# A change to a kernel

A Trainium2 kernel in Tile for eight cores. Each change is traced through the code before it is run; then its result is given, and at the end why.

## The inputs

From the reference program:

~~~python
kernel_name = 'mk_flamingo_gated_d1_seqx_r4_dae9aa'
~~~

The reference program's inputs, by name, type and shape, before any split over the cores:

~~~text
x: bfloat16 [64, 128, 256]
ctx_1024: bfloat16 [64, 128, 256]
mask_BxSxS2_ff1: bfloat16 [64, 128, 128]
g_xattn: bfloat16 [1]
g_ffn: bfloat16 [1]
L0_xattn_Wq: bfloat16 [256, 256]
L0_xattn_bq: bfloat16 [256]
L0_xattn_Wk: bfloat16 [256, 256]
L0_xattn_bk: bfloat16 [256]
L0_xattn_Wv: bfloat16 [256, 256]
L0_xattn_bv: bfloat16 [256]
L0_xattn_Wo: bfloat16 [256, 256]
L0_xattn_bo: bfloat16 [256]
L0_ffn_gate_w: bfloat16 [8, 256]
L0_ffn_w_gate: bfloat16 [8, 1024, 256]
L0_ffn_w_up: bfloat16 [8, 1024, 256]
L0_ffn_w_down: bfloat16 [8, 256, 1024]
~~~

## The kernel

This version passes the check below.

~~~python
import numpy as np
import concourse.bass as bass
import concourse.tile as tile
from concourse import mybir
from concourse.replica_groups import get_cc_xor_peer_info
F32 = mybir.dt.float32
BF = mybir.dt.bfloat16
AF = mybir.ActivationFunctionType
OP = mybir.AluOpType
AX = mybir.AxisListType
ALL8 = ("core_a", "core_b", "hbm")
NB = 8
GB = 4
NG = 2
E = 8
K = 32
def input_shard_spec():
    return {
        "x": (ALL8, None, None),
        "ctx_1024": (ALL8, None, None),
        "mask_BxSxS2_ff1": (ALL8, None, None),
        "L0_ffn_w_gate": (ALL8, None, None),
        "L0_ffn_w_up": (ALL8, None, None),
        "L0_ffn_w_down": (ALL8, None, None),
    }
def _consts():
    c = np.zeros((128, 256), np.float32)
    c[:, 0:128] = np.eye(128)
    p = np.arange(128)
    c[:, 128] = 0.25 * ((p // 16) % 2 == 0)
    c[:, 129] = 0.25 * ((p // 16) % 2 == 1)
    c[:, 130:162] = np.arange(1, 33)[None, :]
    return c
def kernel(tc, ins, outs):
    nc = tc.nc
    PE, DVE, ACT, POOL, SP = nc.tensor, nc.vector, nc.scalar, nc.gpsimd, nc.sync
    groups = [list(range(8))]
    x_in, ctx_in, mask_in = ins["x"], ins["ctx_1024"], ins["mask_BxSxS2_ff1"]
    out = outs[0]
    table = nc.inline_tensor(_consts(), name="ktable")
    with (
        tc.sbuf_pool(name="big", bufs=1) as big,
        tc.sbuf_pool(name="work", bufs=2) as wk,
        tc.psum_pool(name="psA", bufs=4) as psA,
        tc.psum_pool(name="psB", bufs=1) as psB,
    ):
        def t(shape, dt, name):
            return big.tile(shape, dt, name=name)
        early_cm = tc.sbuf_pool(name="early", bufs=1)
        early = early_cm.__enter__()
        def te(shape, dt, name):
            return early.tile(shape, dt, name=name)
        wnat = te([128, 3, 8, 256], BF, "wnat")
        xs = te([128, NB, 256], BF, "xs")
        xnT, cT = {}, {}
        wT = te([128, 4, 2, 256], BF, "wT")
        woT = te([128, 2, 256], BF, "woT")
        cs = te([128, NB, 256], BF, "cs")
        mb = te([128, NB, 128], BF, "mb")
        cst = t([128, 256], F32, "cst")
        wproj = te([128, 4, 2, 256], BF, "wproj")
        gw = t([8, 256], BF, "gw")
        bqk = t([128, 2, 2], BF, "bqk")
        bvT = t([128, 2], BF, "bvT")
        bo_b = t([128, 256], BF, "bo_b")
        gg = t([128, 2], BF, "gg")
        def wload(eng, i):
            nm = ("Wq", "Wk", "Wv", "Wo")[i]
            eng.dma_start(out=wproj[:, i], in_=ins["L0_xattn_" + nm][:, :].rearrange("(n p) d -> p n d", p=128))
        def bload(eng, dst, src, g):
            eng.dma_start(out=dst[:, g * GB:(g + 1) * GB], in_=src[g * GB:(g + 1) * GB].rearrange("b p d -> p b d"))
        def eload(eng, w):
            if w < 2:
                eng.dma_start(out=wnat[:, w], in_=ins[("L0_ffn_w_gate", "L0_ffn_w_up")[w]][0].rearrange("(n p) d -> p n d", p=128))
            else:
                eng.dma_start(out=wnat[:, 2].rearrange("p (a n) d -> p a (n d)", a=2),
                              in_=ins["L0_ffn_w_down"][0].rearrange("(a p) i -> p a i", p=128))
        bload(SP, xs, x_in, 0)
        ACT.dma_start(out=cst[:], in_=table[:, :])
        wload(SP, 1)
        bload(ACT, cs, ctx_in, 0)
        with nc.allow_non_contiguous_dma(reason="small bias columns"):
            SP.dma_start(out=bqk[:, 1], in_=ins["L0_xattn_bk"][:].rearrange("(c p) -> p c", p=128))
            SP.dma_start(out=bqk[:, 0], in_=ins["L0_xattn_bq"][:].rearrange("(c p) -> p c", p=128))
            wload(SP, 0)
            wload(SP, 2)
            SP.dma_start(out=gg[:, 0:1], in_=ins["g_xattn"][:].partition_broadcast(128))
            SP.dma_start(out=gg[:, 1:2], in_=ins["g_ffn"][:].partition_broadcast(128))
            SP.dma_start(out=bvT[:], in_=ins["L0_xattn_bv"][:].rearrange("(c p) -> p c", p=128))
        eload(SP, 0)
        bload(SP, mb, mask_in, 0)
        eload(SP, 1)
        wload(SP, 3)
        SP.dma_start(out=bo_b[:], in_=ins["L0_xattn_bo"][:].partition_broadcast(128))
        bload(SP, xs, x_in, 1)
        bload(SP, cs, ctx_in, 1)
        bload(SP, mb, mask_in, 1)
        eload(SP, 2)
        SP.dma_start(out=gw[:], in_=ins["L0_ffn_gate_w"][:, :])
        order = tc.manual_schedule(engines={mybir.EngineType.DVE, mybir.EngineType.Activation, mybir.EngineType.PE, mybir.EngineType.Pool})
        order.__enter__()
        ident = t([128, 128], BF, "ident")
        identf = cst[:, 0:128]
        sE, sO = cst[:, 128:129], cst[:, 129:130]
        iota = cst[:, 130:162]
        ph = t([128, 8], F32, "ph")
        DVE.memset(ph[:], -0.5)
        va = te([128, NB, 16, 17], BF, "va")
        POOL.memset(va[:, :, :, 16:17], 1.0)
        DVE.tensor_copy(ident[:], cst[:, 0:128])
        warm = t([128, 1], F32, "warm")
        ACT.activation(warm[:], ph[:, 0:1], AF.Exp)
        tg = t([128, 2], F32, "tg")
        bqk_f = t([128, 2, 2], F32, "bqk_f")
        bqE = t([128, 2], F32, "bqE")
        bqO = t([128, 2], F32, "bqO")
        def trps():
            return psB.tile([128, 1024], BF, name="tr", tag="tr", bufs=2)
        def mmps():
            return psB.tile([128, 512], F32, name="mm", tag="mm", bufs=2)
        flip = [0]
        def evac(dst, src):
            flip[0] ^= 1
            if flip[0]:
                DVE.tensor_copy(dst, src)
            else:
                ACT.copy(dst, src)
        def ln(src, dst, tag):
            mv = wk.tile([128, GB, 2], F32, name="mv" + tag)
            for bl in range(GB):
                st = wk.tile([128, 6], F32, name="st" + tag)
                DVE.bn_stats(st[:], src(bl))
                DVE.bn_aggr(mv[:, bl], st[:])
            ve = wk.tile([128, GB], F32, name="ve" + tag)
            DVE.tensor_scalar(ve[:], mv[:, :, 1], 1e-5, None, OP.add)
            rs = wk.tile([128, GB], F32, name="rs" + tag)
            POOL.tensor_tensor(rs[:], ve[:], ph[:, 0:GB], OP.pow)
            for bl in range(GB):
                DVE.tensor_scalar(dst[:, bl], src(bl), mv[:, bl, 0:1], rs[:, bl:bl + 1], OP.subtract, OP.mult)
        xb = t([128, NB, 256], F32, "xb")
        def turn(src, dst, g, copy):
            p = trps()
            for dk in range(2):
                for bl in range(GB):
                    PE.transpose(p[:, dk * 512 + bl * 128: dk * 512 + (bl + 1) * 128], src[:, bl, dk * 128:(dk + 1) * 128], ident[:])
            name = "cT" if dst is cT else "xnT"
            dst[g] = early.tile([128, 2, 512], BF, name=name, tag=name, bufs=1)
            copy(dst[g][:], p[:].rearrange("p (a b) -> p a b", a=2))
        def norm1(g):
            xn = early.tile([128, GB, 256], BF, name="xn1", tag="xn1", bufs=1)
            ln(lambda bl: xs[:, g * GB + bl], xn, "1")
            return xn
        def turn_c(g):
            turn(cs[:, g * GB:(g + 1) * GB], cT, g, ACT.copy)
        qEO = early.tile([128, 2, NB, 2, 128], BF, name="qEO")
        kT = early.tile([128, 2, NB * 128], BF, name="kT")
        def project_k(g):
            sl = slice(g * 512, (g + 1) * 512)
            for c in range(2):
                p = mmps()
                for dk in range(2):
                    PE.matmul(p[:], lhsT=wT[:, 1, dk, c * 128:(c + 1) * 128], rhs=cT[g][:, dk], start=dk == 0, stop=dk == 1)
                ACT.activation(kT[:, c, sl], p[:], AF.Identity, bias=bqk_f[:, 1, c:c + 1])
        def project_q(g):
            sl = slice(g * 512, (g + 1) * 512)
            for c in range(2):
                p = mmps()
                for dk in range(2):
                    PE.matmul(p[:], lhsT=wT[:, 0, dk, c * 128:(c + 1) * 128], rhs=xnT[g][:, dk], start=dk == 0, stop=dk == 1)
                pv = p[:].rearrange("p (b q) -> p b q", b=GB)
                ACT.activation(qEO[:, c, g * GB:(g + 1) * GB, 0], pv, AF.Identity, bias=bqE[:, c:c + 1], scale=sE)
                DVE.tensor_scalar(qEO[:, c, g * GB:(g + 1) * GB, 1], pv, sO, bqO[:, c:c + 1], OP.mult, OP.add)
        def project_v(g):
            for b2 in range(2):
                p = mmps()
                for bb in range(2):
                    b = g * GB + b2 * 2 + bb
                    for dk in range(2):
                        PE.matmul(p[:, bb * 256:(bb + 1) * 256], lhsT=cT[g][:, dk, (b2 * 2 + bb) * 128:(b2 * 2 + bb + 1) * 128], rhs=wT[:, 2, dk], start=dk == 0, stop=dk == 1)
                b = g * GB + b2 * 2
                DVE.tensor_copy(va[:, b:b + 2, :, 0:16], p[:].rearrange("p (b h d) -> p b h d", b=2, h=16))
        def projw(w):
            p = trps()
            for dk in range(2):
                for ot in range(2):
                    PE.transpose(p[:, (dk * 2 + ot) * 128:(dk * 2 + ot + 1) * 128],
                                 wproj[:, w, ot, dk * 128:(dk + 1) * 128], ident[:])
            return p[:, 0:512].rearrange("p (a b) -> p a b", a=2)
        wown = [early.tile([128, 2048], BF, name="wown", tag="wown", bufs=2) for i in range(2)]
        wall = [t([128, 8, 2048], BF, f"wall{i}") for i in range(3)]
        def turn_e(w, dk, copy):
            p = trps()
            for it in range(8):
                PE.transpose(p[:, it * 128:(it + 1) * 128], wnat[:, w, it, dk * 128:(dk + 1) * 128], ident[:])
            copy(wown[w][:, dk * 1024:(dk + 1) * 1024], p[:])
        def turn_d(h, copy):
            p = trps()
            for k4 in range(4):
                for dt in range(2):
                    ik = h * 4 + k4
                    src = wnat[:, 2].rearrange("p (a n) d -> p a (n d)", a=2)[:, dt, ik * 128:(ik + 1) * 128]
                    PE.transpose(p[:, (k4 * 2 + dt) * 128:(k4 * 2 + dt + 1) * 128], src, ident[:])
            copy(wown[2][:, h * 1024:(h + 1) * 1024], p[:])
        xn = norm1(0)
        DVE.tensor_copy(bqk_f[:], bqk[:])
        DVE.tensor_scalar(bqE[:], bqk_f[:, 0], sE, None, OP.mult)
        DVE.tensor_scalar(bqO[:], bqk_f[:, 0], sO, None, OP.mult)
        ACT.copy(wT[:, 1], projw(1))
        turn_c(0)
        ACT.copy(wT[:, 0], projw(0))
        turn(xn, xnT, 0, DVE.tensor_copy)
        project_k(0)
        project_q(0)
        turn_e(0, 0, DVE.tensor_copy)
        turn_e(0, 1, ACT.copy)
        col = tc.collective(replica_groups=groups, shared_outs=[w[:] for w in wall], sems=3)
        cc = col.__enter__()
        incs = []
        def share(i):
            incs.append(cc.remote_dma_broadcast_einops(wall[i][:], wown[i][:], remote_sem=cc.sems[i],
                                                       repeat="R p c -> S p R c"))
        share(0)
        DVE.tensor_copy(wT[:, 2], projw(2))
        project_v(0)
        DVE.tensor_scalar(mb[:, 0:GB], mb[:, 0:GB], 1e9, -1e9, OP.mult, OP.add)
        ACT.activation(tg[:], gg[:], AF.Tanh)
        xinT = [t([128, 2, E, GB * K], BF, f"xinT{g}") for g in range(NG)]
        GT = [t([128, E, 128], BF, f"GT{g}") for g in range(NG)]
        gwT = t([128, 2, 8], BF, "gwT")
        x1 = xb
        rden = t([128, NB, 16], F32, "rden")
        xn2 = [wk.tile([128, GB, 256], BF, name=f"xn2_{g}", bufs=1) for g in range(NG)]
        x2T = [None, None]
        live = {}
        def bias_mm(b, j):
            if j == 0:
                live["S", b] = [psA.tile([128, 512], F32, name="S", tag="S") for _ in range(4)]
            PE.matmul(live["S", b][j][:], lhsT=mb[:, b], rhs=ident[:].unsqueeze(1).to_broadcast([128, 4, 128]), start=True, stop=False)
        def score(b):
            S = live.pop(("S", b))
            for c in range(2):
                for j in range(4):
                    r = slice(32 * j, 32 * j + 32)
                    PE.matmul(S[j][:, c * 256:(c + 1) * 256], lhsT=kT[r, c, b * 128:(b + 1) * 128], rhs=qEO[r, c, b], start=False, stop=c == 1)
            live["pt", b] = pt = early.tile([128, 4, 512], BF, name="pt", tag="pt", bufs=2)
            for j in range(4):
                ACT.activation(pt[:, j], S[j][:], AF.Exp)
        def values(b):
            pt = live.pop(("pt", b))
            o = psB.tile([128, 16, 32], F32, name="mm", tag="mm", bufs=2)
            for j in range(4):
                for c in range(2):
                    for par in range(2):
                        h = 8 * c + 2 * j + par
                        PE.matmul(o[:, h, 0:17], lhsT=pt[:, j, c * 256 + par * 128: c * 256 + (par + 1) * 128], rhs=va[:, b, h], start=True, stop=True)
            DVE.reciprocal(rden[:, b], o[:, :, 16])
            live["at", b] = at = wk.tile([128, 16, 16], BF, name="at")
            DVE.tensor_tensor(at[:], o[:, :, 0:16], rden[:, b].unsqueeze(2).to_broadcast([128, 16, 16]), OP.mult)
        def turn_a(b):
            at = live.pop(("at", b))
            p = trps()
            for dk in range(2):
                PE.transpose(p[:, dk * 128:(dk + 1) * 128], at[:].rearrange("p h d -> p (h d)")[:, dk * 128:(dk + 1) * 128], ident[:])
            live["aT", b] = aT = wk.tile([128, 2, 128], BF, name="aT")
            DVE.tensor_copy(aT[:], p[:, 0:256].rearrange("p (a b) -> p a b", a=2))
        def outproj(b):
            aT = live.pop(("aT", b))
            p = mmps()
            for dk in range(2):
                PE.matmul(p[:, 0:256], lhsT=aT[:, dk], rhs=wT[:, 3, dk], start=dk == 0, stop=dk == 1)
            DVE.tensor_tensor(x1[:, b], p[:, 0:256], xb[:, b], OP.add)
            st = wk.tile([128, 6], F32, name="st2")
            DVE.bn_stats(st[:], x1[:, b])
            mv = wk.tile([128, 2], F32, name="mv2")
            DVE.bn_aggr(mv[:], st[:])
            ve = wk.tile([128, 1], F32, name="ve2")
            DVE.tensor_scalar(ve[:], mv[:, 1:2], 1e-5, None, OP.add)
            rs = wk.tile([128, 1], F32, name="rs2")
            POOL.tensor_tensor(rs[:], ve[:], ph[:, 0:1], OP.pow)
            POOL.tensor_scalar(xn2[b // GB][:, b % GB], x1[:, b], mv[:, 0:1], rs[:], OP.subtract, OP.mult)
        def turn_n(b):
            g, bl = b // GB, b % GB
            if bl == 0:
                x2T[g] = wk.tile([128, 2, GB, 128], BF, name="x2T", bufs=1)
            p = trps()
            for dk in range(2):
                PE.transpose(p[:, dk * 128:(dk + 1) * 128], xn2[g][:, bl, dk * 128:(dk + 1) * 128], ident[:])
            DVE.tensor_copy(x2T[g][:, :, bl], p[:, 0:256].rearrange("p (a b) -> p a b", a=2))
        def route(g):
            pl = mmps()
            for bl in range(GB):
                for dk in range(2):
                    PE.matmul(pl[:, bl * 8:(bl + 1) * 8], lhsT=x2T[g][:, dk, bl], rhs=gwT[:, dk], start=dk == 0, stop=dk == 1)
            lg = pl[:, 0:GB * 8].rearrange("p (b e) -> p b e", b=GB)
            mx = wk.tile([128, GB], F32, name="mx")
            DVE.tensor_reduce(mx[:], lg, AX.X, OP.max)
            df = wk.tile([128, GB, 8], F32, name="df")
            DVE.tensor_tensor(df[:], lg, mx[:].unsqueeze(2).to_broadcast([128, GB, 8]), OP.subtract)
            ex = wk.tile([128, GB, 8], F32, name="ex")
            ACT.activation(ex[:], df[:], AF.Exp)
            yield
            sm = wk.tile([128, GB], F32, name="sm")
            DVE.tensor_reduce(sm[:], ex[:], AX.X, OP.add)
            rsm = wk.tile([128, GB], F32, name="rsm")
            DVE.reciprocal(rsm[:], sm[:])
            af = wk.tile([128, GB, 8], F32, name="af")
            DVE.tensor_tensor(af[:], ex[:], rsm[:].unsqueeze(2).to_broadcast([128, GB, 8]), OP.mult)
            afg = wk.tile([128, GB * 8], BF, name="afg")
            POOL.tensor_scalar(afg[:], af[:].rearrange("p b e -> p (b e)"), tg[:, 1:2], None, OP.mult)
            yield
            pa = mmps()
            PE.transpose(pa[0:32, 0:128], af[:].rearrange("p b e -> p (b e)"), identf)
            w0 = wk.tile([32, 128], F32, name="w0", bufs=1)
            DVE.tensor_copy(w0[:], pa[0:32, 0:128])
            m8 = wk.tile([32, 8], F32, name="m8")
            for r in range(4):
                DVE.max(m8[:], w0[:])
                DVE.match_replace(w0[:], m8[:], w0[:], -1.0)
                if r == 1:
                    yield
            sel = wk.tile([32, 128], F32, name="sel", bufs=1)
            DVE.tensor_scalar(sel[:], w0[:], 0.0, None, OP.is_lt)
            cum = wk.tile([32, 128], F32, name="cum", bufs=1)
            DVE.tensor_tensor_scan(cum[:], cst[0:32, 130:131].to_broadcast([32, 128]), sel[:], 0.0, OP.mult, OP.add)
            pm = wk.tile([32, 128], F32, name="pm", bufs=1)
            DVE.tensor_tensor(pm[:], cum[:], sel[:], OP.mult)
            yield
            pp = mmps()
            PE.transpose(pp[:, 0:32], pm[:], identf[0:32, 0:32])
            pos = wk.tile([128, GB, E], F32, name="pos")
            DVE.tensor_copy(pos[:], pp[:, 0:32].rearrange("p (b e) -> p b e", b=GB))
            P = wk.tile([128, GB, E, K], BF, name="P", bufs=1)
            Gt = wk.tile([128, E, GB, K], BF, name="Gt", bufs=1)
            for bl in range(GB):
                DVE.tensor_tensor(P[:, bl], iota.unsqueeze(1).to_broadcast([128, E, K]), pos[:, bl].unsqueeze(2).to_broadcast([128, E, K]), OP.is_equal)
                POOL.tensor_tensor(Gt[:, :, bl], P[:, bl], afg[:, bl * 8:(bl + 1) * 8].unsqueeze(2).to_broadcast([128, E, K]), OP.mult)
            yield
            for bl in range(GB):
                px = mmps()
                for dk in range(2):
                    PE.matmul(px[:, dk * 256:(dk + 1) * 256], lhsT=xn2[g][:, bl, dk * 128:(dk + 1) * 128], rhs=P[:, bl].rearrange("p e k -> p (e k)"), start=True, stop=True)
                (DVE.tensor_copy, ACT.copy)[bl % 2](xinT[g][:, :, :, bl * K:(bl + 1) * K], px[:].rearrange("p (a e k) -> p a e k", a=2, e=E))
                if bl % 2:
                    yield
            p = trps()
            for e in range(E):
                PE.transpose(p[:, e * 128:(e + 1) * 128], Gt[:, e].rearrange("p b k -> p (b k)"), ident[:])
            ACT.copy(GT[g][:], p[:].rearrange("p (e t) -> p e t", e=E))
            yield
        r0 = None
        for i in range(NB + 3):
            if i < NB:
                bias_mm(i, 0)
                bias_mm(i, 1)
            if 2 <= i <= NB + 1:
                turn_a(i - 2)
            if i < NB:
                bias_mm(i, 2)
                bias_mm(i, 3)
                score(i)
            if 2 <= i <= NB + 1:
                outproj(i - 2)
            if 1 <= i <= NB:
                values(i - 1)
            if i >= 3:
                turn_n(i - 3)
            if i == 0:
                turn_e(1, 0, DVE.tensor_copy)
                turn_e(1, 1, DVE.tensor_copy)
                share(1)
                p3 = projw(3)
                DVE.tensor_copy(woT[:], p3)
                DVE.tensor_scalar(wT[:, 3], p3, tg[:, 0:1], None, OP.mult)
                pb = mmps()
                for dk in range(2):
                    PE.matmul(pb[:, 0:256], lhsT=bvT[:, dk:dk + 1].to_broadcast([128, 128]), rhs=woT[:, dk], start=dk == 0, stop=dk == 1)
                brow = te([128, 256], F32, "brow")
                DVE.tensor_tensor(brow[:], pb[:, 0:256], bo_b[:], OP.add)
                DVE.tensor_scalar(brow[:], brow[:], tg[:, 0:1], None, OP.mult)
                for b in range(GB):
                    POOL.tensor_tensor(xb[:, b], xs[:, b], brow[:], OP.add)
                xn = norm1(1)
                turn_c(1)
            if i == 1:
                project_k(1)
                turn(xn, xnT, 1, DVE.tensor_copy)
            if i == 2:
                project_q(1)
                project_v(1)
                DVE.tensor_scalar(mb[:, GB:], mb[:, GB:], 1e9, -1e9, OP.mult, OP.add)
                for b in range(GB, NB):
                    POOL.tensor_tensor(xb[:, b], xs[:, b], brow[:], OP.add)
            if i == 3:
                wown.append(early.tile([128, 2048], BF, name="wown", tag="wown", bufs=2))
                turn_d(0, DVE.tensor_copy)
                turn_d(1, DVE.tensor_copy)
                share(2)
                for w in range(3):
                    cc.wait_inc(cc.sems[w], incs[w], acquire=[wall[w][:]])
                p = trps()
                for dk in range(2):
                    PE.transpose(p[:, dk * 8:(dk + 1) * 8], gw[:, dk * 128:(dk + 1) * 128], ident[0:8, 0:8])
                DVE.tensor_copy(gwT[:], p[:, 0:16].rearrange("p (a b) -> p a b", a=2))
            if i == 6:
                r0 = route(0)
                next(r0)
            if i > 6:
                next(r0, None)
                if i > 7:
                    next(r0, None)
        for _ in r0:
            pass
        col.__exit__(None, None, None)
        early_cm.__exit__(None, None, None)
        late_cm = tc.sbuf_pool(name="late", bufs=1, reuse_waits="tile")
        late = late_cm.__enter__()
        gath = late.tile([128, 8, NB, 256], BF, name="gath")
        gcol = tc.collective(replica_groups=groups, shared_outs=[gath[:]], sems=NG)
        gc = gcol.__enter__()
        def gate_up(g, e, ig, hT):
            pg = psA.tile([128, 4, 128], F32, name="S", tag="S")
            pu = psA.tile([128, 4, 128], F32, name="S", tag="S")
            for w, pw in ((0, pg), (1, pu)):
                for i4 in range(4):
                    it = ig * 4 + i4
                    for dk in range(2):
                        PE.matmul(pw[:, i4], lhsT=wall[w][:, e, dk * 1024 + it * 128: dk * 1024 + (it + 1) * 128], rhs=xinT[g][:, dk, e], start=dk == 0, stop=dk == 1)
            sg = late.tile([128, 4, 128], BF, name="sg", tag="sg", bufs=2)
            ACT.activation(sg[:], pg[:], AF.Silu)
            DVE.tensor_tensor(hT[:, ig * 4:(ig + 1) * 4], sg[:], pu[:], OP.mult)
        def down(e, hT, xe):
            pd = mmps()
            for ik in range(8):
                PE.matmul(pd[:, 0:256], lhsT=hT[:, ik], rhs=wall[2][:, e, ik * 256:(ik + 1) * 256], start=ik == 0, stop=ik == 7)
            (ACT.copy, DVE.tensor_copy)[e % 2](xe[:, e], pd[:, 0:256])
        def finish(g, xe):
            so = [psB.tile([128, 512], F32, name=n, tag=n, bufs=2) for n in ("mm", "tr", "mm", "tr")]
            for e in range(E):
                for bl in range(GB):
                    r = slice(32 * bl, 32 * bl + 32)
                    PE.matmul(so[bl][:, 0:256], lhsT=GT[g][r, e], rhs=xe[r, e], start=e == 0, stop=e == 7)
            ob = late.tile([128, GB, 256], BF, name=f"ob{g}")
            for bl in range(GB):
                DVE.tensor_tensor(ob[:, bl], so[bl][:, 0:256], x1[:, g * GB + bl], OP.add)
            for arm in tc.SwitchCoreId([mybir.EngineType.Pool, mybir.EngineType.SP]):
                r = arm.logical % 8
                if r:
                    peer = get_cc_xor_peer_info(arm.logical % 128, r, node_id_4=arm.node_id_4)
                    gc.remote_dma(gath[:, r, g * GB:(g + 1) * GB], ob[:], remote_sem=gc.sems[g], pid=peer.peer_pid,
                                  routing_id=peer.peer_routing_id, dma_engine_mask=peer.peer_dma_mask)
                else:
                    gc.wait_entry_barrier(synchronizes=[gath[:]])
                    n = 0
                    for s in range(1, 8):
                        q = get_cc_xor_peer_info((arm.logical % 128) ^ s, s, node_id_4=arm.node_id_4)
                        n += bin(q.peer_dma_mask).count("1")
                    gc.wait_inc(gc.sems[g], n, acquire=[gath[:, :, g * GB:(g + 1) * GB]])
                    for s in range(8):
                        src = ob[:] if s == 0 else gath[:, s, g * GB:(g + 1) * GB]
                        SP.dma_start(out=out[s * NB + g * GB: s * NB + (g + 1) * GB].rearrange("b p d -> p b d"), in_=src)
        xes = [late.tile([128, E, 256], BF, name="xe", tag="xe", bufs=1) for g in range(1)] * 2
        prev = None
        r1 = route(1)
        for k in range(2 * E):
            g, e = divmod(k, E)
            hT = late.tile([128, 8, 128], BF, name="hT", tag="hT", bufs=2)
            gate_up(g, e, 0, hT)
            gate_up(g, e, 1, hT)
            if prev:
                down(*prev)
            if k == E:
                finish(0, xes[0])
            prev = (e, hT, xes[g])
            if g == 0:
                next(r1, None)
        down(*prev)
        finish(1, xes[1])
        gcol.__exit__(None, None, None)
        late_cm.__exit__(None, None, None)
        order.__exit__(None, None, None)
~~~

## The check

Each version is built for the chip and then run in the instruction-level simulator with its race detector on. The run must end, and the outputs must be finite and agree with the reference within bounds. A version can fail by a data race, a semaphore race, a deadlock, NaN or inf, wrong values, a read of memory that it has not written, or a refusal by the build. The simulator fills memory that was never written with NaN and refuses most reads of bytes that still belong to an earlier tile. Tile gives a tile its slot at its first write; tiles of one tag take their slots in the order in which the code first writes them, while other ready work may be reordered; a deadlock over slots is found when the kernel is built. The race detector takes semaphore waits and drains, with what follows from them, as order. Queue order serves between TensorE's matmuls and transposes, except in the row-tile case below; on another engine it does not order a compute instruction's write after an earlier compute instruction's read, whatever the distance. It also counts as data races, when nothing orders them, two engines on one PSUM bank and 32-partition quadrant, reads included; two matmuls from different row tiles of one tiling mode into one bank and quadrant; and two Pool instructions in which different Q7 cores both read or both write the same 16 partitions, the cores being counted from each operand's start partition. A wait on an engine's compute instruction covers its earlier compute instructions. Most reads of SBUF or PSUM bytes last written under another tensor's name are refused, padding included.

## Change 1, to the kernel above

~~~diff
--- before.py
+++ after.py
@@ -52,17 +52,16 @@
             return early.tile(shape, dt, name=name)
         wnat = te([128, 3, 8, 256], BF, "wnat")
         xs = te([128, NB, 256], BF, "xs")
-        xnT, cT = {}, {}
+        xnT, cT, qEO, kT = {}, {}, {}, {}
         wT = te([128, 4, 2, 256], BF, "wT")
-        woT = te([128, 2, 256], BF, "woT")
         cs = te([128, NB, 256], BF, "cs")
         mb = te([128, NB, 128], BF, "mb")
         cst = t([128, 256], F32, "cst")
         wproj = te([128, 4, 2, 256], BF, "wproj")
-        gw = t([8, 256], BF, "gw")
+        gw = te([8, 256], BF, "gw")
         bqk = t([128, 2, 2], BF, "bqk")
         bvT = t([128, 2], BF, "bvT")
-        bo_b = t([128, 256], BF, "bo_b")
+        bo_b = te([128, 256], BF, "bo_b")
         gg = t([128, 2], BF, "gg")
         def wload(eng, i):
             nm = ("Wq", "Wk", "Wv", "Wo")[i]
@@ -105,6 +104,8 @@
         iota = cst[:, 130:162]
         ph = t([128, 8], F32, "ph")
         DVE.memset(ph[:], -0.5)
+        euler = t([128, GB, 8], F32, "euler")
+        DVE.memset(euler[:], float(np.exp(1.0)))
         va = te([128, NB, 16, 17], BF, "va")
         POOL.memset(va[:, :, :, 16:17], 1.0)
         DVE.tensor_copy(ident[:], cst[:, 0:128])
@@ -125,18 +126,21 @@
                 DVE.tensor_copy(dst, src)
             else:
                 ACT.copy(dst, src)
-        def ln(src, dst, tag):
+        def ln_stats(src, tag):
             mv = wk.tile([128, GB, 2], F32, name="mv" + tag)
-            for bl in range(GB):
-                st = wk.tile([128, 6], F32, name="st" + tag)
-                DVE.bn_stats(st[:], src(bl))
-                DVE.bn_aggr(mv[:, bl], st[:])
+            sts = [wk.tile([128, 6], F32, name=f"st{tag}{bl}", bufs=1) for bl in range(GB)]
+            for bl in range(GB):
+                DVE.bn_stats(sts[bl][:], src(bl))
+            for bl in range(GB):
+                DVE.bn_aggr(mv[:, bl], sts[bl][:])
             ve = wk.tile([128, GB], F32, name="ve" + tag)
             DVE.tensor_scalar(ve[:], mv[:, :, 1], 1e-5, None, OP.add)
             rs = wk.tile([128, GB], F32, name="rs" + tag)
             POOL.tensor_tensor(rs[:], ve[:], ph[:, 0:GB], OP.pow)
-            for bl in range(GB):
-                DVE.tensor_scalar(dst[:, bl], src(bl), mv[:, bl, 0:1], rs[:, bl:bl + 1], OP.subtract, OP.mult)
+            return mv, rs
+        def ln_apply(eng, src, dst, mv, rs):
+            for bl in range(GB):
+                eng.tensor_scalar(dst[:, bl], src(bl), mv[:, bl, 0:1], rs[:, bl:bl + 1], OP.subtract, OP.mult)
         xb = t([128, NB, 256], F32, "xb")
         def turn(src, dst, g, copy):
             p = trps()
@@ -146,32 +150,26 @@
             name = "cT" if dst is cT else "xnT"
             dst[g] = early.tile([128, 2, 512], BF, name=name, tag=name, bufs=1)
             copy(dst[g][:], p[:].rearrange("p (a b) -> p a b", a=2))
-        def norm1(g):
-            xn = early.tile([128, GB, 256], BF, name="xn1", tag="xn1", bufs=1)
-            ln(lambda bl: xs[:, g * GB + bl], xn, "1")
-            return xn
         def turn_c(g):
             turn(cs[:, g * GB:(g + 1) * GB], cT, g, ACT.copy)
-        qEO = early.tile([128, 2, NB, 2, 128], BF, name="qEO")
-        kT = early.tile([128, 2, NB * 128], BF, name="kT")
         def project_k(g):
-            sl = slice(g * 512, (g + 1) * 512)
+            kT[g] = early.tile([128, 2, 512], BF, name=f"kT{g}", tag=("kT", "wproj")[g], bufs=1)
             for c in range(2):
                 p = mmps()
                 for dk in range(2):
                     PE.matmul(p[:], lhsT=wT[:, 1, dk, c * 128:(c + 1) * 128], rhs=cT[g][:, dk], start=dk == 0, stop=dk == 1)
-                ACT.activation(kT[:, c, sl], p[:], AF.Identity, bias=bqk_f[:, 1, c:c + 1])
+                ACT.activation(kT[g][:, c], p[:], AF.Identity, bias=bqk_f[:, 1, c:c + 1])
         def project_q(g):
-            sl = slice(g * 512, (g + 1) * 512)
+            qEO[g] = early.tile([128, 2, GB, 2, 128], BF, name=f"qEO{g}", tag=("qEO", "cs")[g], bufs=1)
             for c in range(2):
                 p = mmps()
                 for dk in range(2):
                     PE.matmul(p[:], lhsT=wT[:, 0, dk, c * 128:(c + 1) * 128], rhs=xnT[g][:, dk], start=dk == 0, stop=dk == 1)
                 pv = p[:].rearrange("p (b q) -> p b q", b=GB)
-                ACT.activation(qEO[:, c, g * GB:(g + 1) * GB, 0], pv, AF.Identity, bias=bqE[:, c:c + 1], scale=sE)
-                DVE.tensor_scalar(qEO[:, c, g * GB:(g + 1) * GB, 1], pv, sO, bqO[:, c:c + 1], OP.mult, OP.add)
-        def project_v(g):
-            for b2 in range(2):
+                ACT.activation(qEO[g][:, c, :, 0], pv, AF.Identity, bias=bqE[:, c:c + 1], scale=sE)
+                DVE.tensor_scalar(qEO[g][:, c, :, 1], pv, sO, bqO[:, c:c + 1], OP.mult, OP.add)
+        def project_v(g, halves=(0, 1)):
+            for b2 in halves:
                 p = mmps()
                 for bb in range(2):
                     b = g * GB + b2 * 2 + bb
@@ -201,15 +199,19 @@
                     src = wnat[:, 2].rearrange("p (a n) d -> p a (n d)", a=2)[:, dt, ik * 128:(ik + 1) * 128]
                     PE.transpose(p[:, (k4 * 2 + dt) * 128:(k4 * 2 + dt + 1) * 128], src, ident[:])
             copy(wown[2][:, h * 1024:(h + 1) * 1024], p[:])
-        xn = norm1(0)
+        xn1 = [early.tile([128, GB, 256], BF, name="xn1", tag="xn1", bufs=1)]
+        x0 = lambda bl: xs[:, bl]
+        mv, rs = ln_stats(x0, "1")
         DVE.tensor_copy(bqk_f[:], bqk[:])
         DVE.tensor_scalar(bqE[:], bqk_f[:, 0], sE, None, OP.mult)
         DVE.tensor_scalar(bqO[:], bqk_f[:, 0], sO, None, OP.mult)
+        ln_apply(DVE, x0, xn1[0], mv, rs)
+        POOL.tensor_scalar(mb[:, 0:GB], mb[:, 0:GB], 1e9, -1e9, OP.mult, OP.add)
         ACT.copy(wT[:, 1], projw(1))
         turn_c(0)
         ACT.copy(wT[:, 0], projw(0))
-        turn(xn, xnT, 0, DVE.tensor_copy)
         project_k(0)
+        turn(xn1[0], xnT, 0, DVE.tensor_copy)
         project_q(0)
         turn_e(0, 0, DVE.tensor_copy)
         turn_e(0, 1, ACT.copy)
@@ -221,9 +223,6 @@
                                                        repeat="R p c -> S p R c"))
         share(0)
         DVE.tensor_copy(wT[:, 2], projw(2))
-        project_v(0)
-        DVE.tensor_scalar(mb[:, 0:GB], mb[:, 0:GB], 1e9, -1e9, OP.mult, OP.add)
-        ACT.activation(tg[:], gg[:], AF.Tanh)
         xinT = [t([128, 2, E, GB * K], BF, f"xinT{g}") for g in range(NG)]
         GT = [t([128, E, 128], BF, f"GT{g}") for g in range(NG)]
         gwT = t([128, 2, 8], BF, "gwT")
@@ -241,8 +240,12 @@
             for c in range(2):
                 for j in range(4):
                     r = slice(32 * j, 32 * j + 32)
-                    PE.matmul(S[j][:, c * 256:(c + 1) * 256], lhsT=kT[r, c, b * 128:(b + 1) * 128], rhs=qEO[r, c, b], start=False, stop=c == 1)
-            live["pt", b] = pt = early.tile([128, 4, 512], BF, name="pt", tag="pt", bufs=2)
+                    PE.matmul(S[j][:, c * 256:(c + 1) * 256], lhsT=kT[b // GB][r, c, (b % GB) * 128:(b % GB + 1) * 128], rhs=qEO[b // GB][r, c, b % GB], start=False, stop=c == 1)
+            if b < 6:
+                pt = early.tile([128, 4, 512], BF, name="pt", tag="pt", bufs=2)
+            else:
+                pt = ptx[:, b - 6]
+            live["pt", b] = pt
             for j in range(4):
                 ACT.activation(pt[:, j], S[j][:], AF.Exp)
         def values(b):
@@ -297,7 +300,10 @@
             df = wk.tile([128, GB, 8], F32, name="df")
             DVE.tensor_tensor(df[:], lg, mx[:].unsqueeze(2).to_broadcast([128, GB, 8]), OP.subtract)
             ex = wk.tile([128, GB, 8], F32, name="ex")
-            ACT.activation(ex[:], df[:], AF.Exp)
+            if g == 0:
+                ACT.activation(ex[:], df[:], AF.Exp)
+            else:
+                POOL.tensor_tensor(ex[:], euler[:], df[:], OP.pow)
             yield
             sm = wk.tile([128, GB], F32, name="sm")
             DVE.tensor_reduce(sm[:], ex[:], AX.X, OP.add)
@@ -347,76 +353,100 @@
                 PE.transpose(p[:, e * 128:(e + 1) * 128], Gt[:, e].rearrange("p b k -> p (b k)"), ident[:])
             ACT.copy(GT[g][:], p[:].rearrange("p (e t) -> p e t", e=E))
             yield
-        r0 = None
-        for i in range(NB + 3):
-            if i < NB:
-                bias_mm(i, 0)
-                bias_mm(i, 1)
-            if 2 <= i <= NB + 1:
-                turn_a(i - 2)
-            if i < NB:
-                bias_mm(i, 2)
-                bias_mm(i, 3)
-                score(i)
-            if 2 <= i <= NB + 1:
-                outproj(i - 2)
-            if 1 <= i <= NB:
-                values(i - 1)
-            if i >= 3:
-                turn_n(i - 3)
-            if i == 0:
-                turn_e(1, 0, DVE.tensor_copy)
-                turn_e(1, 1, DVE.tensor_copy)
-                share(1)
-                p3 = projw(3)
-                DVE.tensor_copy(woT[:], p3)
-                DVE.tensor_scalar(wT[:, 3], p3, tg[:, 0:1], None, OP.mult)
-                pb = mmps()
-                for dk in range(2):
-                    PE.matmul(pb[:, 0:256], lhsT=bvT[:, dk:dk + 1].to_broadcast([128, 128]), rhs=woT[:, dk], start=dk == 0, stop=dk == 1)
-                brow = te([128, 256], F32, "brow")
-                DVE.tensor_tensor(brow[:], pb[:, 0:256], bo_b[:], OP.add)
-                DVE.tensor_scalar(brow[:], brow[:], tg[:, 0:1], None, OP.mult)
-                for b in range(GB):
-                    POOL.tensor_tensor(xb[:, b], xs[:, b], brow[:], OP.add)
-                xn = norm1(1)
-                turn_c(1)
-            if i == 1:
-                project_k(1)
-                turn(xn, xnT, 1, DVE.tensor_copy)
-            if i == 2:
-                project_q(1)
-                project_v(1)
-                DVE.tensor_scalar(mb[:, GB:], mb[:, GB:], 1e9, -1e9, OP.mult, OP.add)
-                for b in range(GB, NB):
-                    POOL.tensor_tensor(xb[:, b], xs[:, b], brow[:], OP.add)
-            if i == 3:
-                wown.append(early.tile([128, 2048], BF, name="wown", tag="wown", bufs=2))
-                turn_d(0, DVE.tensor_copy)
-                turn_d(1, DVE.tensor_copy)
-                share(2)
-                for w in range(3):
-                    cc.wait_inc(cc.sems[w], incs[w], acquire=[wall[w][:]])
-                p = trps()
-                for dk in range(2):
-                    PE.transpose(p[:, dk * 8:(dk + 1) * 8], gw[:, dk * 128:(dk + 1) * 128], ident[0:8, 0:8])
-                DVE.tensor_copy(gwT[:], p[:, 0:16].rearrange("p (a b) -> p a b", a=2))
-            if i == 6:
-                r0 = route(0)
-                next(r0)
-            if i > 6:
-                next(r0, None)
-                if i > 7:
-                    next(r0, None)
-        for _ in r0:
-            pass
+        def attend(b):
+            for j in range(4):
+                bias_mm(b, j)
+            score(b)
+        x4 = lambda bl: xs[:, GB + bl]
+        attend(0)
+        project_v(0)
+        turn_e(1, 0, DVE.tensor_copy)
+        turn_e(1, 1, ACT.copy)
+        share(1)
+        ACT.activation(tg[:], gg[:], AF.Tanh)
+        DVE.tensor_scalar(wT[:, 3], projw(3), tg[:, 0:1], None, OP.mult)
+        mv, rs = ln_stats(x4, "1")
+        xn1.append(early.tile([128, GB, 256], BF, name="xn1", tag="xn1", bufs=1))
+        ln_apply(POOL, x4, xn1[1], mv, rs)
+        bias_mm(1, 0)
+        bias_mm(1, 1)
+        pb = mmps()
+        for dk in range(2):
+            PE.matmul(pb[:, 0:256], lhsT=bvT[:, dk:dk + 1].to_broadcast([128, 128]), rhs=wT[:, 3, dk], start=dk == 0, stop=dk == 1)
+        brow = te([128, 256], F32, "brow")
+        DVE.scalar_tensor_tensor(brow[:], bo_b[:], tg[:, 0:1], pb[:, 0:256], OP.mult, OP.add)
+        for b in range(GB):
+            POOL.tensor_tensor(xb[:, b], xs[:, b], brow[:], OP.add)
+        bias_mm(1, 2)
+        bias_mm(1, 3)
+        score(1)
+        values(0)
+        turn_c(1)
+        project_k(1)
+        bias_mm(2, 0)
+        bias_mm(2, 1)
+        turn_a(0)
+        bias_mm(2, 2)
+        bias_mm(2, 3)
+        score(2)
+        outproj(0)
+        values(1)
+        turn(xn1[1], xnT, 1, DVE.tensor_copy)
+        project_q(1)
+        wown.append(early.tile([128, 2048], BF, name="wown", tag="wown", bufs=2))
+        turn_d(0, DVE.tensor_copy)
+        turn_d(1, ACT.copy)
+        share(2)
+        POOL.tensor_scalar(mb[:, GB:], mb[:, GB:], 1e9, -1e9, OP.mult, OP.add)
+        for b in range(GB, NB):
+            POOL.tensor_tensor(xb[:, b], xs[:, b], brow[:], OP.add)
+        bias_mm(3, 0)
+        bias_mm(3, 1)
+        turn_a(1)
+        bias_mm(3, 2)
+        bias_mm(3, 3)
+        score(3)
+        outproj(1)
+        values(2)
+        turn_n(0)
+        project_v(1)
+        p = trps()
+        for dk in range(2):
+            PE.transpose(p[:, dk * 8:(dk + 1) * 8], gw[:, dk * 128:(dk + 1) * 128], ident[0:8, 0:8])
+        DVE.tensor_copy(gwT[:], p[:, 0:16].rearrange("p (a b) -> p a b", a=2))
+        r0 = route(0)
+        bias_mm(4, 0)
+        bias_mm(4, 1)
+        turn_a(2)
+        bias_mm(4, 2)
+        values(3)
+        bias_mm(4, 3)
+        score(4)
+        outproj(2)
+        turn_a(3)
+        turn_n(1)
+        ptx = early.tile([128, 3, 4, 512], BF, name="ptx", tag="wnat", bufs=1)
+        attend(5)
+        outproj(3)
+        turn_n(2)
+        attend(6)
+        turn_n(3)
+        next(r0)
+        values(4)
+        next(r0)
+        attend(7)
+        turn_a(4)
+        next(r0)
+        outproj(4)
+        next(r0)
+        next(r0)
+        values(5)
+        next(r0)
+        turn_a(5)
+        next(r0)
+        for w in range(3):
+            cc.wait_inc(cc.sems[w], incs[w], acquire=[wall[w][:]])
         col.__exit__(None, None, None)
-        early_cm.__exit__(None, None, None)
-        late_cm = tc.sbuf_pool(name="late", bufs=1, reuse_waits="tile")
-        late = late_cm.__enter__()
-        gath = late.tile([128, 8, NB, 256], BF, name="gath")
-        gcol = tc.collective(replica_groups=groups, shared_outs=[gath[:]], sems=NG)
-        gc = gcol.__enter__()
         def gate_up(g, e, ig, hT):
             pg = psA.tile([128, 4, 128], F32, name="S", tag="S")
             pu = psA.tile([128, 4, 128], F32, name="S", tag="S")
@@ -425,7 +455,7 @@
                     it = ig * 4 + i4
                     for dk in range(2):
                         PE.matmul(pw[:, i4], lhsT=wall[w][:, e, dk * 1024 + it * 128: dk * 1024 + (it + 1) * 128], rhs=xinT[g][:, dk, e], start=dk == 0, stop=dk == 1)
-            sg = late.tile([128, 4, 128], BF, name="sg", tag="sg", bufs=2)
+            sg = wk.tile([128, 4, 128], BF, name="sg", bufs=2)
             ACT.activation(sg[:], pg[:], AF.Silu)
             DVE.tensor_tensor(hT[:, ig * 4:(ig + 1) * 4], sg[:], pu[:], OP.mult)
         def down(e, hT, xe):
@@ -442,39 +472,70 @@
             ob = late.tile([128, GB, 256], BF, name=f"ob{g}")
             for bl in range(GB):
                 DVE.tensor_tensor(ob[:, bl], so[bl][:, 0:256], x1[:, g * GB + bl], OP.add)
+            parts = [(0, 4, 0)] if g == 0 else [(0, 2, 1), (2, 4, 2)]
             for arm in tc.SwitchCoreId([mybir.EngineType.Pool, mybir.EngineType.SP]):
                 r = arm.logical % 8
-                if r:
-                    peer = get_cc_xor_peer_info(arm.logical % 128, r, node_id_4=arm.node_id_4)
-                    gc.remote_dma(gath[:, r, g * GB:(g + 1) * GB], ob[:], remote_sem=gc.sems[g], pid=peer.peer_pid,
-                                  routing_id=peer.peer_routing_id, dma_engine_mask=peer.peer_dma_mask)
-                else:
-                    gc.wait_entry_barrier(synchronizes=[gath[:]])
-                    n = 0
-                    for s in range(1, 8):
-                        q = get_cc_xor_peer_info((arm.logical % 128) ^ s, s, node_id_4=arm.node_id_4)
-                        n += bin(q.peer_dma_mask).count("1")
-                    gc.wait_inc(gc.sems[g], n, acquire=[gath[:, :, g * GB:(g + 1) * GB]])
-                    for s in range(8):
-                        src = ob[:] if s == 0 else gath[:, s, g * GB:(g + 1) * GB]
-                        SP.dma_start(out=out[s * NB + g * GB: s * NB + (g + 1) * GB].rearrange("b p d -> p b d"), in_=src)
-        xes = [late.tile([128, E, 256], BF, name="xe", tag="xe", bufs=1) for g in range(1)] * 2
+                for lo, hi, sem in parts:
+                    b0, b1 = g * GB + lo, g * GB + hi
+                    if r:
+                        peer = get_cc_xor_peer_info(arm.logical % 128, r, node_id_4=arm.node_id_4)
+                        gc.remote_dma(gath[:, r, b0:b1], ob[:, lo:hi], remote_sem=gc.sems[sem], pid=peer.peer_pid,
+                                      routing_id=peer.peer_routing_id, dma_engine_mask=peer.peer_dma_mask)
+                    else:
+                        if lo == 0:
+                            gc.wait_entry_barrier(synchronizes=[gath[:]])
+                        n = 0
+                        for s in range(1, 8):
+                            q = get_cc_xor_peer_info((arm.logical % 128) ^ s, s, node_id_4=arm.node_id_4)
+                            n += bin(q.peer_dma_mask).count("1")
+                        gc.wait_inc(gc.sems[sem], n, acquire=[gath[:, :, b0:b1]])
+                        for s in range(8):
+                            src = ob[:, lo:hi] if s == 0 else gath[:, s, b0:b1]
+                            SP.dma_start(out=out[s * NB + b0: s * NB + b1].rearrange("b p d -> p b d"), in_=src)
+        def rest():
+            yield outproj(5)
+            yield values(6)
+            yield next(r0, None)
+            yield turn_n(4)
+            yield turn_a(6)
+            yield outproj(6)
+            yield values(7)
+            yield turn_n(5)
+            yield turn_a(7)
+            yield outproj(7)
+            yield turn_n(6)
+            yield None
+            yield turn_n(7)
+            yield from route(1)
+        xe = wk.tile([128, E, 256], BF, name="xe", bufs=1)
         prev = None
-        r1 = route(1)
+        fill = rest()
         for k in range(2 * E):
             g, e = divmod(k, E)
-            hT = late.tile([128, 8, 128], BF, name="hT", tag="hT", bufs=2)
+            hT = wk.tile([128, 8, 128], BF, name="hT", bufs=2)
             gate_up(g, e, 0, hT)
+            if k == E + 1:
+                finish(0, xe)
+            else:
+                next(fill, None)
             gate_up(g, e, 1, hT)
+            next(fill, None)
             if prev:
                 down(*prev)
-            if k == E:
-                finish(0, xes[0])
-            prev = (e, hT, xes[g])
-            if g == 0:
-                next(r1, None)
+                if k < E - 1:
+                    next(fill, None)
+            if k == E - 1:
+                for _ in fill:
+                    pass
+                early_cm.__exit__(None, None, None)
+                late_cm = tc.sbuf_pool(name="late", bufs=1, reuse_waits="tile")
+                late = late_cm.__enter__()
+                gath = late.tile([128, 8, NB, 256], BF, name="gath")
+                gcol = tc.collective(replica_groups=groups, shared_outs=[gath[:]], sems=NG + 1)
+                gc = gcol.__enter__()
+            prev = (e, hT, xe)
         down(*prev)
-        finish(1, xes[1])
+        finish(1, xe)
         gcol.__exit__(None, None, None)
         late_cm.__exit__(None, None, None)
         order.__exit__(None, None, None)
~~~

### Trace

1. Hunks in order.
- `woT` goes. `gw` and `bo_b` move to `early`. `qEO` and `kT` become dicts of per-group tiles.
- `euler` [128,4,8] F32 is new in `big`.
- `ln` splits into `ln_stats` (four `st` tiles, bufs=1) and `ln_apply(eng)`.
- `kT[1]` takes tag `wproj`, `qEO[1]` tag `cs`, `ptx` tag `wnat`.
- The mask scaling moves to Pool. Tanh and `project_v(0)` come later.
- `route(1)` uses Pool pow in place of Exp.
- The attention loop is written out. Its tail becomes the generator `rest()` inside the expert loop.
- `sg`, `hT` and `xe` move to `wk`. `late` and `gcol` open at k=7.
- `finish(0)` moves to k=9. `finish(1)` sends two parts on `gc.sems[1]` and `gc.sems[2]`.

2. Is `kT[1]` over `wproj` safe? The last read of `wproj` is `projw(3)`, and `project_k(1)` comes after it in PE order. Bytes: `wproj` 4·2·256·2 = 4096, `kT[1]` 2·512·2 = 2048. The slot is large enough and its release does not depend on the new writer.

3. `qEO[1]` over `cs`: both are 4096 bytes. The last `cs` read is `turn_c(1)`, ahead of `project_q(1)`. `ptx` over `wnat`: 3·4·512·2 = 12288 against 3·8·256·2 = 12288. The last `wnat` readers are `turn_d(0)` and `turn_d(1)`. The first `ptx` write is the Exp of `attend(6)`. Index `b - 6` gives 0 and 1, within 3, and `values` reads the same slices.

4. Per-group indexing: b=0 reads `kT[0][r,c,0:128]`, b=3 reads 384:512, and b=4 reads `kT[1]` at 0:128. `qEO[1]` and `kT[1]` are written before `score(4)`. The indices agree with the writes.

5. Are the `pt` slots free of a cycle? There are two slots. pt2 needs `values(0)`, pt3 needs `values(1)`, pt4 needs `values(2)` and pt5 needs `values(3)`. The text has `values(3)` between `bias_mm(4, 2)` and `bias_mm(4, 3)`, before `attend(5)`. No first write waits for a later reader. Each set of `S` tiles is read by the Exp of the previous score before the next `bias_mm`. `at` and `aT` never have more than two live.

6. Single-slot tiles. `cT[1]` is written at `turn_c(1)`, after `project_k(0)` and `project_v(0)` have read `cT[0]`. `xnT[1]` follows `project_q(0)`. `xn1[1]` is written on Pool after the transposes of `xn1[0]`. `wown[2]` needs `share(0)`, issued long before.

7. The arithmetic of `brow`. Before: (bv·Wo + bo)·tg. Now `wT[:, 3]` already carries tg, so `pb` is bv·Wo·tg, and `scalar_tensor_tensor` gives bo·tg + pb. The values are equal up to bf16 rounding. Only one tensor input lies in PSUM, which the Trainium skill allows for VectorE. `tg` is written by Tanh ahead of its first reader.

8. `POOL.tensor_tensor(ex[:], euler[:], df[:], OP.pow)` is e^df. In the same operand order `ve ^ -0.5` gave the inverse root. df ≤ 0, so the result lies in (0,1]. All operands are in SBUF, as Pool requires, and `euler` is filled by the memset. The mask scaling on Pool is also SBUF only, and precedes `attend(0)` for the first half and `bias_mm(4, 0)` for the second.

9. Do Pool neighbours conflict across Q7 cores? Every new Pool operand starts at partition 0 and covers 128 partitions, so core k keeps partitions 16k..16k+15 throughout. The pow that writes `rs` and the `ln_apply` that reads it stay on the same core's partitions, and Tile adds the dependency.

10. Does `route(0)` finish in time? Its yields: after `ex`, `afg`, r==1, `pm`, `Gt`, bl=1, bl=3, `GT`. Seven `next(r0)` calls precede the expert loop, so `xinT[0]` is complete at k=0. The eighth is `yield next(r0, None)` in `rest`, before `finish(0)`. `turn_n(0..3)` all precede the first `next(r0)`. `x2T[1]` is first written in `turn_n(4)`, after the route matmuls of group 0.

11. Count of `fill`: 13 items plus 8 stages = 21. k=0 takes 2. k=1..6 take 3 each, making 20. k=7 takes the 21st, then `for _ in fill` drains the rest. So `values(7)` precedes `early_cm.__exit__`, and `xinT[1]` is whole before k=8. Each outproj/turn_n and values/turn_a pair is in order: `outproj(5)` uses the aT of `turn_a(5)`, and `outproj(7)` precedes `turn_n(7)`.

12. One `xe` for both groups. At k=8, `down(*prev)` writes e=7 of group 0. At k=9, `finish(0, xe)` reads it before `down` writes e=0 of group 1. The `mm`, `tr`, `mm`, `tr` tiles are first written in bl order at e=0, one tile per row tile.

13. Semaphores in `finish(1)`. Senders issue `ob[:, 0:2]` on sem 1 and `ob[:, 2:4]` on sem 2. The receiver waits on each for n, summed over the same masks, and each semaphore serves one part. `sems=NG + 1` gives three. `gath[:, :, b0:b1]` are 4:6 and 6:8, disjoint. The entry barrier is waited for at lo == 0, ahead of both.

14. The `wall` waits now stand just before `col.__exit__`. All three shares are issued earlier, and the first `wall` read is in `gate_up`, later. They cannot block what they wait for.

15. Space, padded to 32 bytes. `big`: wall 98304, xb 8192, xinT 8192, GT 4096, cst 1024, rden 512, ident 256, euler 128, ten small ones 320 = 121024. `wk`: layer-norm and statistics tiles 576, at and aT 2048, xn2 4096, x2T 2048, route tiles 3456, P and Gt 4096, sg 2048, hT 4096, xe 4096 = 26560. `early`: 12288 + five of 4096 (xs, wT, cs, wproj, qEO) + five of 2048 (mb, kT, xnT, cT, xn1) + gw and bo_b 1024 + va 4352 + wown 8192 + pt 8192 + brow 1024 = 65792. The total is 213376.

16. The Trainium skill gives about 208 KiB, 212992, so the padded sum is 384 over. Without padding of the small tiles it is 212812, under. The rounding and the exact capacity lie in the builder, which is not printed. This stays open and is the chief risk.

17. Weighing: values, slots, generator counts and semaphores all hold. The only fault candidate is a build refusal for space, within 0.2 percent of an approximate limit. The sharing of `wproj`, `cs` and `wnat` brings the sum down to that limit, which makes a fit somewhat likelier. The riskiest new access is `ptx` over `wnat`, closed by `turn_d(1, ACT.copy)` preceding `attend(6)`. The forecast is a pass, with a space refusal as the alternative.

Verdict before the run: it passes the check (chance of passing: 64 in 100).

### Result

The version was refused by the build.

~~~text
ValueError: Not enough space for pool "early" with 64.25 kb per partition, max_allocated=0 in MemoryType.SB. There was 63.71875 kb per partition left
Pool allocated at kernel.py:61
~~~

## Trying a fix

Steps 15 and 16 found this: step 15's 65792 bytes are the message's 64.25 kb for "early", against 63.71875 kb (65248) left. The shortage is 544 bytes. Dropping the 512-byte `sel` and `pm` from `wk` returns 1024 and keeps every new placement.

~~~diff
--- before.py
+++ after.py
@@ -325,13 +325,11 @@
                 if r == 1:
                     yield
-            sel = wk.tile([32, 128], F32, name="sel", bufs=1)
-            DVE.tensor_scalar(sel[:], w0[:], 0.0, None, OP.is_lt)
+            DVE.tensor_scalar(w0[:], w0[:], 0.0, None, OP.is_lt)
             cum = wk.tile([32, 128], F32, name="cum", bufs=1)
-            DVE.tensor_tensor_scan(cum[:], cst[0:32, 130:131].to_broadcast([32, 128]), sel[:], 0.0, OP.mult, OP.add)
-            pm = wk.tile([32, 128], F32, name="pm", bufs=1)
-            DVE.tensor_tensor(pm[:], cum[:], sel[:], OP.mult)
+            DVE.tensor_tensor_scan(cum[:], cst[0:32, 130:131].to_broadcast([32, 128]), w0[:], 0.0, OP.mult, OP.add)
+            DVE.tensor_tensor(cum[:], cum[:], w0[:], OP.mult)
             yield
             pp = mmps()
-            PE.transpose(pp[:, 0:32], pm[:], identf[0:32, 0:32])
+            PE.transpose(pp[:, 0:32], cum[:], identf[0:32, 0:32])
             pos = wk.tile([128, GB, E], F32, name="pos")
             DVE.tensor_copy(pos[:], pp[:, 0:32].rearrange("p (b e) -> p b e", b=GB))
~~~

The room left for "early" becomes 66272 bytes against 65792, 480 to spare; "late" needs only 36864. Both in-place steps read and write the same elements, and the transpose of group 0's `cum` precedes group 1's `w0` and `cum` in the code, so no slot cycle arises. The values are unchanged. The remaining risk is a second fault that the space refusal hid, perhaps in the reused tags or in the collective opened at k=7. Chance of passing: 80 in 100.

The patched version passed the check.

The run confirms the fit and finds no hidden second fault under the check; it was not made on a chip. The patch cures the refusal. Neither tile's removal alone would do, since 512 is below 544. Given up are the separate slots: group 1's `w0` and `cum` now wait for longer uses by group 0, though every pool placement of the change stays. `bufs=1` on `sg` would free 1024 too, at the price of its double buffer.

## Why change 1 failed

The deciding rule, that pools open together must fit one partition, comes from the message; the Trainium skill (SBUF) gives about 208 KiB. Before the change `sg`, `hT` and `xe`, 10240 bytes, lived in `late`, opened only after `early` closed. By the same count the passing kernel needed 121920 + 16256 + 71936 = 210112. Now those tiles stand beside `early`, which shrinks by only 6144, while `big` shrinks by 896.

On a chip. The build refuses this version, so no program exists and nothing reaches a chip.

The trace in hindsight. Step 15's sum is right. Step 16 went wrong in leaving the matter open: its padded sum already exceeded even the generous 212992 by 384. An unpadded count was set beside it, "Without padding of the small tiles it is 212812, under", although step 15 itself had rounded slots to 32 bytes, and the run that passed came only after 1024 bytes were freed.

Step 17 then argued that tag sharing "makes a fit somewhat likelier". Those savings were already inside the 213376, so they were counted twice. It did not weigh the other side, which step 15 had counted in `wk`: `sg`, `hT` and `xe` left `late`.

The exact limit of 212832, 160 bytes below 208 KiB, follows from the message and step 15's sums, but the printed shapes and `bufs` show the overrun without it. The patched version passed with the tag sharing, the generator order and the semaphores untouched, so no second fault showed behind the refusal.

To carry over. When a change adds tiles, or moves them into a pool that is open beside others, add up all pools open together with slots rounded up. If that sum exceeds the stated limit, forecast the refusal instead of looking for an unrounded count that fits.
